# A change to a kernel

A Trainium2 kernel in raw Bass. Each change is traced through the code before it is run; then its result is given, and at the end why.

## The inputs

From the reference program:

~~~python
kernel_name = 'mk_adaln_d2_jaxref_r8_752cd1'
~~~

The reference program's inputs, by name, type and shape:

~~~text
L0_attn_x: float32 [4, 256, 256]
L0_attn_Wq: float32 [256, 2048]
L0_attn_Wk: float32 [256, 2048]
L0_attn_Wv: float32 [256, 2048]
L0_attn_Wz: float32 [256, 2048]
L0_attn_Wa: float32 [256, 16]
L0_attn_Wb: float32 [256, 16]
L0_attn_conv_q_w: float32 [2048, 4]
L0_attn_conv_k_w: float32 [2048, 4]
L0_attn_conv_v_w: float32 [2048, 4]
L0_attn_norm_w: float32 [2048]
L0_attn_Wout: float32 [2048, 256]
L0_ffn_lut: float32 [16]
L0_ffn_gate_idx: int32 [688, 256]
L0_ffn_up_idx: int32 [688, 256]
L0_ffn_down_idx: int32 [256, 688]
L0_c: float32 [4, 256]
L0_wmod: float32 [256, 1536]
L1_attn_wq_codes: float32 [256, 2048]
L1_attn_wq_scales: float32 [8, 2048]
L1_attn_bq: float32 [2048]
L1_attn_wk_codes: float32 [256, 2048]
L1_attn_wk_scales: float32 [8, 2048]
L1_attn_bk: float32 [2048]
L1_attn_wv_codes: float32 [256, 2048]
L1_attn_wv_scales: float32 [8, 2048]
L1_attn_bv: float32 [2048]
L1_attn_wo_codes: float32 [2048, 256]
L1_attn_wo_scales: float32 [64, 256]
L1_attn_bo: float32 [256]
L1_ffn_norm_w: float32 [256]
L1_ffn_gate_w: float32 [32, 256]
L1_ffn_w13: float32 [32, 256, 256]
L1_ffn_w2: float32 [32, 128, 256]
L1_ffn_shared_gate_w: float32 [256, 128]
L1_ffn_shared_up_w: float32 [256, 128]
L1_ffn_shared_down_w: float32 [128, 256]
L1_c: float32 [4, 256]
L1_wmod: float32 [256, 1536]
~~~

## The kernel

This version passes the check below. Parts that the changes do not touch are left out, as marked.

~~~python
from contextlib import ExitStack
import concourse.bass as bass
from concourse import mybir
ALU = mybir.AluOpType
ACT = mybir.ActivationFunctionType
AX = mybir.AxisListType
F32 = mybir.dt.float32
F32R = mybir.dt.float32r
I32 = mybir.dt.int32
U32 = mybir.dt.uint32
P = 128
B, S, D = 4, 256, 256
T = B * S
KC = D // P
NT = T // P
H, HD, TAPS = 16, 128, 4
# ... lines 17 to 20 left out
UPC = KC * INTER
LUTC = 2 * UPC + MT * D
LW = LUTC // H
LTURN = LUT // 2
# ... lines 25 to 30 stand in the diff
assert LW * H == LUTC and HD == P
C_ID, C_ONE, C_INV, C_STRICT, C_MASK, C_SEAM, C_COS, C_SIN, C_IOTA, C_TOK = 0, 128, 256, 384, 512, 640, 643, 899, 1155, 1187
C_SEL = 1195
# ... lines 34 to 43 stand in the diff
    def norm(tag, step, k=KC - 1):
        order = [t for t in ("n0", "r0", "n1", "n2", "n3", "n4")
                 if t not in {"mean": "r0 n4", "centred": "r0 n4", "scaled": "r0 n4", "out": "r0 n4", "sq": "r0", "var": "r0", "rows": "r0", "rows_sb": "r0"}
                 .get(step, "").split()]
# ... lines 48 to 53 stand in the diff
        with nc.sbuf_tensor(name, [P, cols], F32) as t:
            plain = t[:, :]
        return plain, sb(name + "_r", cols, F32R)
    with ctx:
        psum = ctx.enter_context(nc.psum_tensor("psum", [P, 8 * 512], F32))[:, :]
        def bank(i, n=512):
            return psum[:, i * 512:i * 512 + n]
# ... lines 61 to 66 stand in the diff
        iota_e, tok_id = cst[:, C_IOTA:C_IOTA + E], cst[:, C_TOK:C_TOK + NT]
        small = sb("small", 680)
        used = [0]
        def few(n):
            v = small[:, used[0]:used[0] + n]
            used[0] += n
            assert used[0] <= 640
            return v
        mod = [few(6 * KC * B), few(6 * KC * B)]
        msgn, mabs = few(6 * KC * B), few(6 * KC * B)
        stat, rstd, neg_half = few(NT), few(NT), few(2 * NT)
        ct = [few(KC * B), few(KC * B)]
        a_tok, a_head = few(H * NT), few(NT)
        ssq_s, rqk0, rqk1 = few(2 * NT), few(2 * NT), few(2 * NT)
        rqk = [rqk0, rqk1]
# ... lines 82 to 88 stand in the diff
        def carve(*sizes, base=0, of=arena):
            o, v = base, []
            for n in sizes:
                v.append(of[:, o:o + n])
                o += n
            assert o <= ARENA, o
            return v
# ... lines 96 to 108 left out
        ln_c, ln_sq, ln_b, rb, gsb, hsb0, hsb1, post_idx, post_tmp = carve(KC * T, KC * T, T, T, T, T, T, LPOST, 4 * LPOST)
# ... lines 110 to 115 left out
        pt_h, pt_l = carve(4 * 512, 4 * 512, base=11 * T, of=arena_r)
        code, scl, w10, w11 = carve(QKV, QKV, QKV, QKV, base=15 * T)
        wqh0, wqh1, wql0, wql1 = carve(QK, QK, QK, QK, base=15 * T + 4 * QKV, of=arena_r)
        (wo_c,) = carve(H * D, base=15 * T + 4 * QKV + 4 * QK)
        (wo_s,) = carve(H * D, base=9 * T)
# ... lines 121 to 136 stand in the diff
            return v.rearrange("p (b s) -> p b s", b=B)
        def by_tile(v, n=P):
            return v.rearrange("p (i t) -> p i t", t=n)
        def over_cols(v, n):
            return v.unsqueeze(2).broadcast_to([P, v.shape[1], n])
        def over_tiles(v, n):
            return v.unsqueeze(1).broadcast_to([P, n, v.shape[1]])
# ... lines 144 to 148 left out
        def mean_pe(pe, tag, changed=None):
# ... lines 150 to 155 left out
            i.then_inc(norm(tag, "mean")[0], 1)
        def select(i):
            return cst[:, C_SEL + 2 * NT - 1 - i:C_SEL + 4 * NT - 1 - i]
        def var_pe(pe, tag):
            for k in range(KC):
                pe.wait_ge(*norm(tag, "sq", k))
# ... lines 162 to 164 left out
            i.then_inc(norm(tag, "rows")[0], 1)
            pe.wait_ge(*norm(tag, "rows_sb"))
            nc.tensor.transpose(bank(3)[:, 0:2 * NT], ln_b[0:2 * NT, 0:P], ident[0:2 * NT, 0:2 * NT])\
                .then_inc(norm(tag, "var")[0], 1)
# ... lines 169 to 225 left out
        def slot(i):
            return psum[:, i * T:i * T + T]
# ... lines 228 to 246 left out
        def since(h, n):
            return not isinstance(h, int) or h >= n
# ... lines 249 to 251 left out
        def _(sp):
# ... lines 253 to 259 left out
            sp.dma_start(lut, a["lut"].broadcast_to([P, LUT])).then_inc(sg("in_lut"), 16)
            sp.dma_start(pre_idx.bitcast(I32), a["idx_pre"]).then_inc(sg("in_idx"), 16)
# ... lines 262 to 267 left out
            def lut_out(h, hh):
                sp.wait_ge(sg("a0_lut_add"), LTURN * (h + 1))
                sp.dma_start(lut_w[:, bass.ds(LPRE + hh * LW, LW)], lacc).then_inc(sg("a0_lut_out"), 16)
            def turn(h, hh, par, ahead):
                if since(h, 1):
                    sp.wait_ge(sg("a0_gm"), h)
                sp.dma_start(gate[:, 0:T], b_rows[bass.ds(h, 1), :].broadcast_to([P, T])).then_inc(sg("a0_b"), 16)
# ... lines 275 to 280 left out
                if ahead:
                    sp.wait_ge(sg("a0_z"), h + 1)
                    sp.dma_start(wh[par], a["w_qkvz"][h + 2]).then_inc(sg(f"a0_w{par}"), 16)
                if par == 1:
                    lut_out(h, hh)
# ... lines 286 to 291 stand in the diff
                turn(2 * i, i, 0, True)
                turn(2 * i + 1, i, 1, True)
            turn(H - 2, H // 2 - 1, 0, False)
            turn(H - 1, H // 2 - 1, 1, False)
            sp.wait_ge(sg("a0_z"), H)
            sp.wait_ge(sg("a0_lut_out"), 16 * (H // 2))
            sp.dma_start(wout, a["w_out"]).then_inc(sg("in_wout"), 16)
            sp.wait_ge(sg("a0_gT_sb"), H)
            sp.dma_start(post_idx.bitcast(I32), a["idx_post"]).then_inc(sg("in_idx"), 16)
            sp.wait_ge(sg("lut_post_dve"), LUT - 1)
            sp.wait_ge(sg("lut_post_pool"), LUT - 1)
            sp.wait_ge(sg("attn_out"), KC)
# ... lines 304 to 310 left out
            for g in range(4):
                sp.dma_start(wo_s[32 * g:32 * g + 32, :], a["wo_scales"][g:g + 1, :].broadcast_to([32, H * D]))\
                    .then_inc(sg("in_wo"), 16)
# ... lines 314 to 351 stand in the diff
            sp.wait_ge(sg("out_written"), 16 * KC)
        @block.tensor
        def _(pe):
# ... lines 355 to 370 left out
            def by_halves(dst, w_h, w_l, x_h, x_l, start, stop):
                nc.tensor.matmul(dst, w_l, x_h, start=start, stop=False, skip_group_check=True)
                nc.tensor.matmul(dst, w_h, x_l, start=False, stop=False, skip_group_check=True)
                return nc.tensor.matmul(dst, w_h, x_h, start=False, stop=stop, skip_group_check=True)
            pe.wait_ge(*norm("n0", "out"))
# ... lines 376 to 393 left out
            def turn(h, hh, par, st):
# ... lines 395 to 459 left out
                if 2 in st:
# ... lines 461 to 463 left out
                    for i in range(NT):
                        o = slot(1)[:, i * P:i * P + P]
                        m = nc.tensor.matmul(o, A[:, i * P:i * P + P], v_tok[:, i * P:i * P + P], start=True, stop=(i % 2 == 0),
                                             skip_group_check=True)
# ... lines 468 to 588 left out
            pe.wait_ge(sg("in_lo"), KC)
# ... lines 590 to 596 left out
            pe.wait_ge(sg("xr"), 1)
            for t in range(NT):
                for k in range(KC):
# ... lines 600 to 660 stand in the diff
            for l in range(2):
                nc.scalar.activation(ct[l], ct[l], ACT.Silu).then_inc(sg("silu_c"), 1)
            square_act(act, "n0", ln_c, ("n0", "centred"))
            act.wait_ge(sg("ba_ps"), 1)
            nc.scalar.activation(ba_sb, psum[0:2 * H, 4 * 512:4 * 512 + T], ACT.Copy).then_inc(sg("ba_sb"), 1)
            def turn(h, hh, par, st):
                def cw(w, j):
                    return par_in[:, bass.ds(M_CW + (w * H + h) * TAPS + j, 1)]
                def silu_and_tap(w, s, dst):
# ... lines 670 to 672 left out
                    nc.scalar.activation(by_batch(u[s])[:, :, PAD:PAD + S], by_batch(slot({"q": 0, "k": 1, "v": 0}[s])),
                                         ACT.Silu).then_inc(sg("a0_silu_" + s), 1)
                    act.wait_ge(sg("a0_silu_" + s), h + 1)
                    if s == "v":
                        if since(h, 2):
                            act.wait_ge(sg("a0_vT"), h - 1)
                    elif since(h, 1):
                        act.wait_ge(sg("a0_sw_" + s), 32 * h)
                        act.wait_ge(sg("a0_rc_" + s), h)
                        act.wait_ge(sg("a0_sq_" + s), h)
                    nc.scalar.activation(by_batch(dst), by_batch(u[s])[:, :, 0:S], ACT.Copy, scale=cw(w, 0))\
# ... lines 684 to 690 stand in the diff
                    act.wait_ge(sg("a0_gT"), h - 1)
                    nc.scalar.activation(G[:, bass.ds((h - 2) * T, T)], psum[:, 4 * 512:4 * 512 + T], ACT.Copy,
                                         scale=par_in[:, bass.ds(M_NW + h - 2, 1)]).then_inc(sg("a0_gT_sb"), 1)
                if 1 in st:
# ... lines 695 to 701 left out
                    act.wait_ge(sg("a0_z"), h + 1)
                    if since(h, 2):
                        act.wait_ge(sg("a0_gT"), h - 1)
                    nc.scalar.activation(sz[par], slot(1), ACT.Silu).then_inc(sg("a0_silu_z"), 1)
                    act.wait_ge(sg("a0_ab"), h + 1)
                    nc.scalar.activation(gate, gate, ACT.Tanh, scale=0.5).then_inc(sg("a0_tanh"), 1)
                if 2 in st:
                    act.wait_ge(sg("a0_vT"), h)
                    if since(h, 2):
                        act.wait_ge(sg("a0_o"), h - 1)
                    act.wait_ge(sg("a0_rqk"), h)
# ... lines 713 to 716 left out
                    m.then_inc(sg("a0_v_tok"), 1)
                    act.wait_ge(sg("a0_o"), h)
                    if since(h, 2):
                        act.wait_ge(sg("a0_sqo"), h - 1)
# ... lines 721 to 738 left out
            def turn1(h, hh, par, st):
# ... lines 740 to 752 left out
                def pt_upper(b):
                    act.wait_ge(sg("a1_T"), 4 * (h - 1) + b + 1)
                    nc.scalar.activation(pt_h[:, b * 512:b * 512 + 512], bank(6 + b % 2), ACT.Copy).then_inc(sg("a1_pt_hi"), 1)
                if 1 in st:
                    act.wait_ge(sg("a1_wmul"), h + 1)
                    nc.scalar.activation(w1_h[par], w1[par][:, 0:QK], ACT.Copy).then_inc(sg("a1_w_hi"), 1)
# ... lines 759 to 777 left out
                if 1 in st:
                    act.wait_ge(sg("a1_v"), h + 1)
                    nc.scalar.activation(v_h[par], slot(0), ACT.Copy).then_inc(sg("a1_hi"), 1)
            for k in range(KC):
                act.wait_ge(*norm("n2", "out", k))
                nc.scalar.activation(chunk(hh_h, k), chunk(h_t, k), ACT.Copy).then_inc(sg("in_hi"), 1)
# ... lines 784 to 825 stand in the diff
                dve.wait_ge(sg("mod_ps"), l + 1)
                n = KC * B
                done = sg("mod")
                nc.vector.tensor_copy(mod[l], bank(6 + l)[:, 0:6 * n]).then_inc(done, 1)
                dve.wait_ge(done, 4 * l + 1)
# ... lines 831 to 836 left out
                i.then_inc(done, 1)
                dve.wait_ge(done, 4 * l + 2)
# ... lines 839 to 841 left out
                i.then_inc(done, 1)
                dve.wait_ge(done, 4 * l + 3)
# ... lines 844 to 846 left out
                i.then_inc(done, 1)
                dve.wait_ge(done, 4 * l + 4)
# ... lines 849 to 910 left out
                    nc.vector.tensor_tensor(A, psum[:, 4 * 512:4 * 512 + BAND], gm, ALU.mult).then_inc(sg("a0_A"), 1)
# ... lines 912 to 973 left out
            def turn1(h, hh, par, st):
# ... lines 975 to 991 left out
                def lower(n, dst, src, upper, bias=None):
                    dve.wait_ge(sg("a1_hi"), 3 * h + n)
                    if bias is None:
                        m = nc.vector.tensor_tensor(dst, src, upper.bitcast(F32), ALU.subtract)
                    else:
                        m = nc.vector.scalar_tensor_tensor(dst, src, par_in[:, bass.ds(M_BQKV + bias, 1)], upper.bitcast(F32),
                                                           ALU.add, ALU.subtract)
                    m.then_inc(sg("a1_lo"), 1)
# ... lines 1000 to 1025 left out
                if 2 in st:
                    dve.wait_ge(sg("a1_o"), h)
                    nc.vector.tensor_scalar(G[:, bass.ds((h - 1) * T, T)], slot(1), par_in[:, bass.ds(M_BQKV + 2 * H + h - 1, 1)],
                                            None, ALU.add).then_inc(sg("a1_o_sb"), 1)
            turns1(dve, turn1)
            for k in range(KC):
                dve.wait_ge(sg("attn_out"), KC + k + 1)
# ... lines 1033 to 1040 left out
            dve.wait_ge(*norm("n4", "spread"))
            for k in range(KC):
                i = nc.vector.scalar_tensor_tensor(chunk(xr, k), chunk(h_t, k), par_in[:, M_RMS + k:M_RMS + k + 1],
                                                   psum[:, 4 * 512:4 * 512 + T], ALU.mult, ALU.mult)
            i.then_inc(sg("xr"), 1)
            link, step = sg("moe_link"), [0]
            def done(ins):
# ... lines 1048 to 1060 stand in the diff
            for t in range(NT):
                i = nc.vector.max(m8[:, t * 8:t * 8 + 8], ex[:, t * E:t * E + E])
            done(i)
            for t in range(NT):
# ... lines 1065 to 1124 stand in the diff
                pool.wait_ge(sg("lut_tmp"), j + 1)
                if j > 1:
                    pool.wait_ge(sg("lut_pre"), j - 1)
                nc.gpsimd.tensor_tensor(lut_w[:, 0:LPRE], pre_tmp[:, 0:LPRE] if j == 1 else lut_w[:, 0:LPRE],
                                        pre_tmp[:, j * LPRE:j * LPRE + LPRE], ALU.add).then_inc(sg("lut_pre"), 1)
            pool.wait_ge(*norm("n0", "out"))
# ... lines 1131 to 1133 left out
            i.then_inc(sg("pool_set"), 1)
            pool.wait_ge(sg("a_sb"), 1)
            pool.wait_ge(sg("in_cst"), 16)
            def turn(h, hh, par, st):
# ... lines 1138 to 1141 left out
                def add(js):
                    for j in js:
# ... lines 1144 to 1146 left out
                        if j == 1 and par == 0:
                            if since(h, 1):
                                pool.wait_ge(sg("a0_lut_out"), 16 * hh)
                            nc.gpsimd.tensor_tensor(lacc, lt[0], lt[1], ALU.add).then_inc(sg("a0_lut_add"), 2)
                        else:
                            pool.wait_ge(sg("a0_lut_add"), LTURN * h + j)
                            nc.gpsimd.tensor_tensor(lacc, lacc, lt[j], ALU.add).then_inc(sg("a0_lut_add"), 1)
                if 1 in st:
                    nc.gpsimd.tensor_copy(a_head, a_tok[:, bass.ds(h * NT, NT)]).then_inc(sg("a0_a"), 1)
# ... lines 1156 to 1161 left out
                    nc.gpsimd.tensor_tensor(blocks(gate), blocks(gate), over_cols(a_head, P), ALU.mult).then_inc(sg("a0_ab"), 1)
# ... lines 1163 to 1167 left out
                    nc.gpsimd.tensor_tensor(rqk[1 - par], ssq_s, neg_half, ALU.pow).then_inc(sg("a0_rqk"), 1)
                if 1 in st:
                    for j, s in enumerate("qk"):
                        pool.wait_ge(sg("a0_conv_" + s), 3 * h + 3)
                        if since(h, 1):
                            pool.wait_ge(sg("a0_S"), h)
# ... lines 1174 to 1185 left out
            def weights(h, par):
# ... lines 1187 to 1189 left out
                nc.gpsimd.tensor_tensor(w1[par], code, scl, ALU.mult).then_inc(sg("a1_wmul"), 1)
# ... lines 1191 to 1196 left out
            nc.gpsimd.tensor_tensor(wo_c, wo_c, wo_s, ALU.mult).then_inc(sg("a1_womul"), 1)
            rstd_pool(pool, "n2")
            weights_lower(0, 0)
            weights(1, 1)
            weights_lower(1, 1)
            with pool.Fori(1, H // 2) as i:
                for par in range(2):
# ... lines 1204 to 1241 stand in the diff
    from concourse.bass_utils import run_bass_kernel_spmd as _run
    x = {k: np.asarray(v) for k, v in inputs.items()}
    def rows(w):
        return np.ascontiguousarray(w.reshape(-1, P, w.shape[1]).transpose(1, 0, 2)).reshape(P, -1)
# ... lines 1246 to 1299 left out
    code_rows = nc.dram_tensor("code_rows", (NE, T), F32, kind="Internal").ap()
# ... lines 1301 to 1304 left out
~~~

## The check

Each version is built for the chip and then run in the instruction-level simulator with its race detector on. The run must end, and the outputs must be finite and agree with the reference within bounds. A version can fail by a data race, a semaphore race, a deadlock, NaN or inf, wrong values, a read of memory that it has not written, or a refusal by the build. The simulator fills memory that was never written with NaN and refuses most reads of bytes that still belong to an earlier tile.

## Change 1, to the kernel above

~~~diff
--- before.py
+++ after.py
@@ -25,6 +25,11 @@
 LPRE, LPOST = 2 * LW, 6 * LW
 E, TOPK, CAP = 32, 4, 256
 NE = E + 1
+ROW = D + E
+SLOTS = E * CAP
+NOWHERE = 1 << 20
+RING, WRING = 6, 4
+HALF = CAP // 2
 QKV = 3 * KC * P
 EW = 3 * D
 SCALE = float(HD) ** -0.5
@@ -34,10 +39,18 @@
 C_ALL = C_SEL + 4 * NT - 1
 M_CW, M_NW, M_WBA, M_BQKV, M_BO, M_RMS, M_GW = 0, 192, 208, 272, 320, 322, 324
 M_ALL = 324 + KC * E
+REUSED = {"moe_T": "a0_q", "moe_xT_0": "a0_k", "moe_xT_1": "a0_v", "moe_up_0": "a0_z", "moe_up_1": "a0_S", "moe_act": "a0_A",
+          "moe_silu": "a0_o", "moe_eo_0": "a0_g", "moe_eo_1": "a0_gT", "moe_down": "a0_vT", "moe_xt": "a0_v_tok",
+          "moe_sh_up": "a0_tanh", "moe_mask": "a0_gm", "moe_count": "a0_rqk", "moe_sum": "a0_ab", "moe_xt_ps": "a0_gT_sb",
+          "moe_sh_down": "a0_sqo", "moe_y0": "a0_silu_q", "moe_wov": "a0_silu_k", "moe_slot": "a0_silu_v",
+          "moe_dst": "a0_silu_z"}
 def build(nc, a, out, b_rows, code_rows):
     ctx = ExitStack()
+    slot_rows = nc.dram_tensor("slot_rows", (SLOTS, ROW), F32, kind="Internal").ap()
+    out_rows = nc.dram_tensor("out_rows", (T * TOPK, D), F32, kind="Internal").ap()
     named = {}
     def sg(name):
+        name = REUSED.get(name, name)
         if name not in named:
             named[name] = ctx.enter_context(nc.semaphore(name))
         return named[name]
@@ -48,6 +61,12 @@
         if step in ("centred", "sq", "scaled", "out"):
             return sg("norm_" + step), order.index(tag) * KC + k + 1
         return sg("norm_" + step), order.index(tag) + 1
+    def at(name, n):
+        return sg(name), n + (H if name in REUSED else 0)
+    def rows_back(t):
+        if t < RING:
+            return sg(f"moe_xb{t}"), 16 * (-(-(E - t) // RING) + 1)
+        return sg(f"moe_w{t - RING}"), 16 * (E // WRING + 1)
     def sb(name, cols, dt=F32):
         return ctx.enter_context(nc.sbuf_tensor(name, [P, cols], dt))[:, :]
     def twice(name, cols):
@@ -61,6 +80,7 @@
         x_t, h_t = sb("x_t", KC * T), sb("h_t", KC * T)
         cst, par_in = sb("cst", C_ALL), sb("par_in", M_ALL)
         lut_w, lut_w_r = twice("lut_w", LUTC)
+        nowhere, nil = sb("nowhere", ROW), sb("nil", D)
         ident, ones, inv_d = cst[:, C_ID:C_ID + P], cst[:, C_ONE:C_ONE + P], cst[:, C_INV:C_INV + P]
         strict, mask, seam = cst[:, C_STRICT:C_STRICT + P], cst[:, C_MASK:C_MASK + P], cst[:, C_SEAM:C_SEAM + PAD]
         cos_t, sin_t = cst[:, C_COS:C_COS + S], cst[:, C_SIN:C_SIN + S]
@@ -82,7 +102,7 @@
         ss_all = few(H * NT)
         nmax, rsum, rinv = few(8), few(8), few(8)
         lut = few(LUT)
-        a_star = few(2)
+        tok4 = few(NT)
         ARENA = 25408
         arena, arena_r = twice("arena", ARENA)
         G, halves = twice("G", H * T)
@@ -121,16 +141,23 @@
         hh_h, hh_l = lut_w_r[:, 0:KC * T], lut_w_r[:, KC * T:2 * KC * T]
         q_h, q_l, v_h, v_l = [qh0, qh1], [ql0, ql1], [vh0, vh1], [vl0, vl1]
         prob, w1, w1_h, w1_l = [p0, p1], [w10, w11], [wqh0, wqh1], [wql0, wql1]
-        (xr, we0, we1, cb0, cb1, sg0, sg1, aa0, aa1, ov, code_t, oh, lg, ex, mk, eqs, pos, tot, m8, mi, mif) = carve(
-            KC * T, EW, EW, T, T, T, T, T, T, T, T, NT * E, NT * E, NT * E, NT * E, NT * E, NT * E, NT * E,
-            NT * 8, NT * 8, NT * 8, base=5 * T)
-        we, code_b, sgl, aa = [we0, we1], [cb0, cb1], [sg0, sg1], [aa0, aa1]
-        xr_h, xr_l = halves[:, 0:KC * T], halves[:, KC * T:2 * KC * T]
-        aa_h = [halves[:, (2 * KC + i) * T:(2 * KC + i + 1) * T] for i in range(2)]
-        aa_l = [halves[:, (2 * KC + 2 + i) * T:(2 * KC + 3 + i) * T] for i in range(2)]
-        eh = [halves[:, (2 * KC + 4) * T + i * EW:(2 * KC + 4) * T + i * EW + EW] for i in range(2)]
-        el = [halves[:, (2 * KC + 4) * T + (2 + i) * EW:(2 * KC + 4) * T + (3 + i) * EW] for i in range(2)]
-        t_star = small[0:1, 640:640 + NE].bitcast(I32)
+        (xr, we0, we1, we2, we3) = carve(KC * T, EW, EW, EW, EW, base=5 * T)
+        we = [we0, we1, we2, we3]
+        moe_tiles = carve(*[2 * ROW] * RING, *[2 * CAP] * 2, *[CAP] * 4, *[2 * D] * RING, T, D, base=10 * T)
+        xb, moe_tiles = moe_tiles[:RING], moe_tiles[RING:]
+        xT, sgl, aa, eo = moe_tiles[0:2], moe_tiles[2:4], moe_tiles[4:6], moe_tiles[6:6 + RING]
+        wov_t, over = moe_tiles[6 + RING:]
+        (eqall, prod, lg, ex, mk, rank, val, far, m8, mi, mif, slot_f, slot_i, w4, mx, sm) = carve(
+            TOPK * NT * E, TOPK * NT * E, *[NT * E] * 6, NT * 8, NT * 8, NT * 8, NT * TOPK, NT * TOPK, NT * TOPK, NT, NT,
+            base=10 * T + RING * 2 * ROW + 4 * CAP + 4 * CAP + RING * 2 * D + T + D)
+        def carve_g(o, *sizes):
+            v = []
+            for n in sizes:
+                v.append(G[:, o:o + n])
+                o += n
+            assert o <= H * T
+            return v
+        wsh, sgs, aas, y0, xt, o4 = carve_g(0, EW, T, T, KC * T, NT * ROW, NT * TOPK * D)
         def chunk(t, k):
             return t[:, k * T:(k + 1) * T]
         def by_batch(v):
@@ -286,6 +313,11 @@
                     if ahead:
                         sp.wait_ge(sg("a0_lut_tmp"), LTURN * (h + 1))
                         sp.dma_start(lidx_i, a["idx"][hh + 1]).then_inc(sg("a0_idx"), 16)
+                sp.dma_start(slot_rows.rearrange("(h p r) c -> h p r c", h=H, p=P)[h],
+                             nowhere.unsqueeze(1).broadcast_to([P, SLOTS // (H * P), ROW])).then_inc(sg("moe_fill"), 16)
+                sp.dma_start(out_rows.rearrange("(h p r) c -> h p r c", h=H, p=P)[h],
+                             nil.unsqueeze(1).broadcast_to([P, T * TOPK // (H * P), D])).then_inc(sg("moe_fill"), 16)
+            sp.wait_ge(sg("pool_fill"), 1)
             turn(0, 0, 0, True)
             turn(1, 0, 1, True)
             with sp.Fori(1, H // 2 - 1) as i:
@@ -314,38 +346,38 @@
             with sp.Fori(1, H) as h:
                 sp.wait_ge(sg("a1_wmul"), h)
                 load1(h)
-            def load_up(e, par):
-                sp.dma_start(we[par][:, 0:2 * D], a["w_moe"][e][:, 0:2 * D]).then_inc(sg(f"moe_w13_{par}"), 16)
-            def load_down(e, par):
-                sp.dma_start(we[par][:, 2 * D:EW], a["w_moe"][e][:, 2 * D:EW]).then_inc(sg(f"moe_w2_{par}"), 16)
-            def load_code(e, par):
-                sp.dma_start(code_b[par], code_rows[bass.ds(e, 1), :].broadcast_to([P, T])).then_inc(sg(f"moe_c{par}"), 16)
             sp.wait_ge(sg("a1_o"), H)
-            for e in range(2):
-                load_up(e, e)
-                load_down(e, e)
-            sp.wait_ge(sg("moe_codeT"), 1)
-            sp.dma_start(code_rows, code_t[0:NE, :]).then_inc(sg("code_rows"), 16)
-            sp.wait_ge(sg("code_rows"), 16)
-            for e in range(2):
-                load_code(e, e)
-            for e in range(2):
-                sp.wait_ge(sg("moe_w13_lo"), e + 1)
-                load_up(e + 2, e)
-            def load_e(e, par, ahead=True):
-                sp.wait_ge(sg("moe_act"), 2 * (e - 1))
-                load_code(e, par)
-                sp.wait_ge(sg("moe_w2_lo"), e - 1)
-                load_down(e, par)
-                if ahead:
-                    sp.wait_ge(sg("moe_w13_lo"), e + 1)
-                    load_up(e + 2, par)
-            with sp.Fori(1, NE // 2 - 1) as i:
-                load_e(2 * i, 0)
-                load_e(2 * i + 1, 1)
-            load_e(NE - 3, 0)
-            load_e(NE - 2, 1, ahead=False)
-            load_e(NE - 1, 0, ahead=False)
+            for e in range(WRING):
+                sp.dma_start(we[e], a["w_moe"][e]).then_inc(sg(f"moe_w{e}"), 16)
+            sp.wait_ge(sg("attn_out"), 2 * KC)
+            sp.dma_start(wsh, a["w_moe"][E]).then_inc(sg("moe_wsh"), 16)
+            def load_rows(e):
+                sp.dma_start(xb[e % RING].rearrange("p (r c) -> p r c", c=ROW),
+                             slot_rows[e * CAP:(e + 1) * CAP, :].rearrange("(r p) c -> p r c", p=P))\
+                    .then_inc(sg(f"moe_xb{e % RING}"), 16)
+            sp.wait_ge(*at("moe_in", 16 * NT * TOPK))
+            for e in range(RING):
+                load_rows(e)
+            for e in range(E):
+                sp.wait_ge(*at(f"moe_eo_{e % 2}", e // 2 + 1))
+                if e >= 2:
+                    sp.wait_ge(*at(f"moe_over{e % 2}", 16 * (e // 2)))
+                sp.dma_start(code_rows[e:e + 1, 0:D], eo[e % RING][P - 1:P, D:2 * D]).then_inc(sg(f"moe_over{e % 2}"), 16)
+                if e + WRING < E:
+                    sp.wait_ge(*at("moe_down", e + 1))
+                    sp.dma_start(we[e % WRING], a["w_moe"][e + WRING]).then_inc(sg(f"moe_w{e % WRING}"), 16)
+                if e >= 2 and e - 2 + RING < E:
+                    sp.wait_ge(*at(f"moe_sc{(e - 2) % RING}", 32 * ((e - 2) // RING + 1)))
+                    load_rows(e - 2 + RING)
+            for r in range(2):
+                sp.wait_ge(*at(f"moe_over{r}", 16 * (E // 2)))
+            for r in range(RING):
+                sp.wait_ge(*at(f"moe_sc{r}", 32 * (-(-(E - r) // RING))))
+            sp.dma_start(over[0:E, :], code_rows[0:E, 0:D]).then_inc(sg("in_over"), 16)
+            for t in range(NT):
+                sp.dma_start(o4[:, t * TOPK * D:(t + 1) * TOPK * D],
+                             out_rows[t * P * TOPK:(t + 1) * P * TOPK, :].rearrange("(p j) c -> p (j c)", j=TOPK))\
+                    .then_inc(rows_back(t)[0], 16)
             for k in range(KC):
                 sp.wait_ge(sg("y_out"), k + 1)
                 sp.dma_start(out[:, k * T:(k + 1) * T], chunk(x_t, k)).then_inc(sg("out_written"), 16)
@@ -600,61 +632,86 @@
                     i = nc.tensor.matmul(bank(4)[:, t * E:t * E + E], xr[:, k * T + t * P:k * T + t * P + P],
                                          par_in[:, M_GW + k * E:M_GW + k * E + E], start=(k == 0), stop=(k == KC - 1))
             i.then_inc(sg("moe_logits"), 1)
-            pe.wait_ge(sg("in_hi"), KC + 1)
-            pe.wait_ge(sg("in_lo"), KC + 1)
-            def up_e(e, par):
-                pe.wait_ge(sg("moe_w13_hi"), e + 1)
-                pe.wait_ge(sg("moe_w13_lo"), e + 1)
-                for j, (ready, done) in enumerate((("moe_silu", "moe_g"), ("moe_gu", "moe_u"))):
-                    if since(e, 1):
-                        pe.wait_ge(sg(ready), e)
-                    for n in range(2):
-                        for k in range(KC):
-                            w, c = slice(k * D + j * P, k * D + j * P + P), slice(k * T + n * 512, k * T + n * 512 + 512)
-                            i = by_halves(slot(j)[:, n * 512:n * 512 + 512], eh[par][:, w], el[par][:, w], xr_h[:, c], xr_l[:, c],
-                                          k == 0, k == KC - 1)
-                    i.then_inc(sg(done), 1)
-            up_e(0, 0)
-            pe.wait_ge(sg("moe_mask"), 1)
-            nc.tensor.matmul(bank(5)[:, 0:NT * E], strict, mk, start=True, stop=True)
-            nc.tensor.matmul(bank(6)[:, 0:NT * E], ones, mk, start=True, stop=True).then_inc(sg("moe_count"), 1)
-            pe.wait_ge(sg("moe_oh"), 1)
             for t in range(NT):
-                i = nc.tensor.matmul(bank(7)[0:1, 0:E], tok_id[:, t:t + 1], oh[:, t * E:t * E + E], start=(t == 0), stop=(t == NT - 1))
-            i.then_inc(sg("moe_star_ps"), 1)
-            pe.wait_ge(sg("moe_code"), 1)
+                for k in range(KC):
+                    i = nc.tensor.transpose(bank(t // 2)[:, (t % 2) * D + k * P:(t % 2) * D + k * P + P],
+                                            xr[:, k * T + t * P:k * T + t * P + P], ident)
+                if t % 2:
+                    i.then_inc(sg("moe_xt_ps"), 1)
+            pe.wait_ge(*at("moe_wsh", 16))
+            for j in range(2):
+                pe.wait_ge(*at("moe_xt", 2 * j + 2))
+                for n in range(2):
+                    for k in range(KC):
+                        i = nc.tensor.matmul(bank(2 * j + n), wsh[:, k * D + j * P:k * D + j * P + P],
+                                             xr[:, k * T + n * 512:k * T + n * 512 + 512], start=(k == 0), stop=(k == KC - 1))
+                i.then_inc(sg("moe_sh_up"), 1)
+            pe.wait_ge(*at("moe_mask", 1))
+            for s in range(NT):
+                i = nc.tensor.matmul(bank(5)[:, s * E:NT * E], ones if s else strict, mk[:, 0:(NT - s) * E], start=(s == 0),
+                                     stop=(s == NT - 1), skip_group_check=True)
+            i.then_inc(sg("moe_count"), 1)
+            pe.wait_ge(*at("moe_wov", 1))
             for t in range(NT):
-                i = nc.tensor.transpose(psum[0:E, 4 * 512 + t * P:4 * 512 + t * P + P],
-                                        ex[:, t * E:t * E + E], ident)
-            i.then_inc(sg("moe_codeT_ps"), 1)
-            def down_e(e, par, first=False, last=False):
-                pe.wait_ge(sg("moe_w2_hi"), e + 1)
-                pe.wait_ge(sg("moe_w2_lo"), e + 1)
-                pe.wait_ge(sg("moe_hi"), e + 1)
-                pe.wait_ge(sg("moe_lo"), e + 1)
+                i = nc.tensor.transpose(psum[0:E, 6 * 512 + t * P:6 * 512 + t * P + P], far[:, t * E:t * E + E], ident)
+            i.then_inc(sg("moe_wov_ps"), 1)
+            pe.wait_ge(*at("moe_sh_act", 1))
+            for m in range(KC):
+                for n in range(2):
+                    i = nc.tensor.matmul(bank(2 * m + n), wsh[:, 2 * D + m * P:2 * D + m * P + P], aas[:, n * 512:n * 512 + 512],
+                                         start=True, stop=True)
+                i.then_inc(sg("moe_sh_down"), 1)
+            def turn_rows(e):
+                pe.wait_ge(*at(f"moe_xb{e % RING}", 16 * (e // RING + 1)))
+                if e >= 2:
+                    pe.wait_ge(*at(f"moe_xT_{e % 2}", e // 2))
+                for k in range(KC):
+                    for r in range(2):
+                        i = nc.tensor.transpose(bank(e % 2)[:, k * CAP + r * P:k * CAP + r * P + P],
+                                                xb[e % RING][:, r * ROW + k * P:r * ROW + k * P + P], ident)
+                i.then_inc(sg("moe_T"), 1)
+            def up_e(e):
+                pe.wait_ge(*at(f"moe_w{e % WRING}", 16 * (e // WRING + 1)))
+                pe.wait_ge(*at(f"moe_xT_{e % 2}", e // 2 + 1))
+                if e >= 2:
+                    pe.wait_ge(*at("moe_act", e - 1))
+                for j in range(2):
+                    for k in range(KC):
+                        i = nc.tensor.matmul(bank(2 + 2 * (e % 2) + j)[:, 0:CAP],
+                                             we[e % WRING][:, k * D + j * P:k * D + j * P + P],
+                                             xT[e % 2][:, k * CAP:(k + 1) * CAP], start=(k == 0), stop=(k == KC - 1))
+                    i.then_inc(sg(f"moe_up_{j}"), 1)
+            def down_e(e):
+                pe.wait_ge(*at("moe_act", e + 1))
+                if e >= 2:
+                    pe.wait_ge(*at(f"moe_eo_{e % 2}", e // 2))
+                for r in range(2):
+                    i = nc.tensor.matmul(bank(6 + e % 2)[:, r * D:(r + 1) * D], aa[e % 2][:, r * P:(r + 1) * P],
+                                         we[e % WRING][:, 2 * D:EW], start=True, stop=True)
+                i.then_inc(sg("moe_down"), 1)
+            pe.wait_ge(*at("moe_y0", KC))
+            pe.wait_ge(*at("moe_wov_sb", 1))
+            turn_rows(0)
+            turn_rows(1)
+            up_e(0)
+            for e in range(E):
+                if e + 2 < E:
+                    turn_rows(e + 2)
+                if e + 1 < E:
+                    up_e(e + 1)
+                down_e(e)
+            pe.wait_ge(sg("in_over"), 16)
+            for m in range(KC):
+                for n in range(2):
+                    nc.tensor.matmul(bank(2 * m + n), over[0:E, m * P:m * P + P], wov_t[0:E, n * 512:n * 512 + 512],
+                                     start=True, stop=False, skip_group_check=True)
+            for t in range(NT):
+                pe.wait_ge(*at("moe_sum", TOPK * (t + 1)))
                 for m in range(KC):
-                    for n in range(2):
-                        w, c = slice(2 * D + m * P, 2 * D + m * P + P), slice(n * 512, n * 512 + 512)
-                        i = by_halves(bank(4 + 2 * m + n), eh[par][:, w], el[par][:, w], aa_h[par][:, c], aa_l[par][:, c],
-                                      first, last)
-                    if last or m == KC - 1:
-                        i.then_inc(sg("moe_down"), 1)
-            up_e(1, 1)
-            up_e(2, 0)
-            pe.wait_ge(sg("moe_codeT"), 1)
-            pe.wait_ge(sg("moe_star"), 1)
-            down_e(0, 0, first=True)
-            up_e(3, 1)
-            down_e(1, 1)
-            with pe.Fori(2, NE // 2) as i:
-                up_e(2 * i, 0)
-                down_e(2 * i - 2, 0)
-                up_e(2 * i + 1, 1)
-                down_e(2 * i - 1, 1)
-            up_e(NE - 1, 0)
-            down_e(NE - 3, 0)
-            down_e(NE - 2, 1)
-            down_e(NE - 1, 0, last=True)
+                    i = nc.tensor.matmul(psum[:, m * T + t * P:m * T + t * P + P],
+                                         o4[:, t * TOPK * D + m * P:t * TOPK * D + m * P + P], ident,
+                                         start=False, stop=(t % 4 == 3), skip_group_check=True)
+            i.then_inc(sg("moe_routed"), 1)
         @block.scalar
         def _(act):
             act.wait_ge(sg("in_c"), 32)
@@ -684,7 +741,7 @@
                         .then_inc(sg("a0_tap_" + s), 1)
                 if 1 in st:
                     if not since(h, 1):
-                        act.wait_ge(sg("pool_set"), 3)
+                        act.wait_ge(sg("pool_set"), 2)
                         act.wait_ge(sg("in_par"), 16)
                     silu_and_tap(0, "q", cq)
                 if 3 in st:
@@ -784,42 +841,39 @@
             turns1(act, turn1)
             square_act(act, "n3", ln_c, ("n3", "centred"))
             square_act(act, "n4", h_t, ("n3", "out"))
-            def upper_13(e, par, hh):
-                act.wait_ge(sg(f"moe_w13_{par}"), 16 * (hh + 1))
-                if since(e, 2):
-                    act.wait_ge(sg("moe_u"), e - 1)
-                nc.scalar.activation(eh[par][:, 0:2 * D], we[par][:, 0:2 * D], ACT.Copy).then_inc(sg("moe_w13_hi"), 1)
-            act.wait_ge(sg("attn_out"), 2 * KC)
-            upper_13(0, 0, 0)
-            upper_13(1, 1, 0)
-            act.wait_ge(sg("xr"), 1)
-            nc.scalar.activation(xr_h, xr, ACT.Copy).then_inc(sg("in_hi"), 1)
-            act.wait_ge(sg("moe_shifted"), 1)
+            act.wait_ge(*at("moe_shifted", 1))
             nc.scalar.activation(ex, lg, ACT.Exp).then_inc(sg("moe_exp"), 1)
-            act.wait_ge(sg("moe_codeT_ps"), 1)
-            act.wait_ge(sg("pool_set"), 4)
-            nc.scalar.activation(code_t[0:E, :], psum[0:E, 4 * 512:4 * 512 + T], ACT.Copy).then_inc(sg("moe_codeT"), 1)
-            def expert(e, par, hh, ahead=True):
-                act.wait_ge(sg("moe_g"), e + 1)
-                if since(e, 2):
-                    act.wait_ge(sg("moe_gu"), e - 1)
-                nc.scalar.activation(sgl[par], slot(0), ACT.Silu).then_inc(sg("moe_silu"), 1)
-                act.wait_ge(sg(f"moe_w2_{par}"), 16 * (hh + 1))
-                if since(e, 2):
-                    act.wait_ge(sg("moe_down"), e - 1)
-                nc.scalar.activation(eh[par][:, 2 * D:EW], we[par][:, 2 * D:EW], ACT.Copy).then_inc(sg("moe_w2_hi"), 1)
-                act.wait_ge(sg("moe_act"), 2 * (e + 1))
-                nc.scalar.activation(aa_h[par], aa[par], ACT.Copy).then_inc(sg("moe_hi"), 1)
-                if ahead:
-                    upper_13(e + 2, par, hh + 1)
-            expert(0, 0, 0)
-            expert(1, 1, 0)
-            with act.Fori(1, NE // 2 - 1) as i:
-                expert(2 * i, 0, i)
-                expert(2 * i + 1, 1, i)
-            expert(NE - 3, 0, NE // 2 - 1)
-            expert(NE - 2, 1, NE // 2 - 1, ahead=False)
-            expert(NE - 1, 0, NE // 2, ahead=False)
+            for i in range(NT // 2):
+                act.wait_ge(*at("moe_xt_ps", i + 1))
+                nc.scalar.activation(by_tile(xt, ROW)[:, 2 * i:2 * i + 2, 0:D], by_tile(bank(i), D), ACT.Copy)\
+                    .then_inc(sg("moe_xt"), 1)
+            act.wait_ge(*at("moe_sh_up", 1))
+            nc.scalar.activation(sgs, slot(0), ACT.Silu).then_inc(sg("moe_sh_silu"), 1)
+            act.wait_ge(*at("moe_wov_ps", 1))
+            nc.scalar.activation(wov_t[0:E, :], psum[0:E, 6 * 512:6 * 512 + T], ACT.Copy).then_inc(sg("moe_wov_sb"), 1)
+            def rows_e(e):
+                act.wait_ge(*at("moe_T", e + 1))
+                if e >= 2:
+                    act.wait_ge(*at("moe_up_1", e - 1))
+                nc.scalar.activation(xT[0], bank(0), ACT.Copy).then_inc(sg("moe_xT_0"), 1)
+            def silu_e(e):
+                act.wait_ge(*at("moe_up_0", e + 1))
+                if e >= 2:
+                    act.wait_ge(*at("moe_act", e - 1))
+                nc.scalar.activation(sgl[e % 2], bank(2 + 2 * (e % 2))[:, 0:CAP], ACT.Silu).then_inc(sg("moe_silu"), 1)
+            rows_e(0)
+            silu_e(0)
+            for e in range(E):
+                if e % 2 == 0 and e + 2 < E:
+                    rows_e(e + 2)
+                if e + 1 < E:
+                    silu_e(e + 1)
+                if e % 2:
+                    act.wait_ge(*at("moe_down", e + 1))
+                    if e >= RING:
+                        act.wait_ge(*at(f"moe_over{e % 2}", 16 * ((e - RING) // 2 + 1)))
+                        act.wait_ge(*at(f"moe_sc{e % RING}", 32 * (e // RING)))
+                    nc.scalar.activation(eo[e % RING], bank(7), ACT.Copy).then_inc(sg("moe_eo_1"), 1)
         @block.vector
         def _(dve):
             def modulation(l):
@@ -1048,13 +1102,20 @@
                 step[0] += 1
                 ins.then_inc(link, 1)
                 dve.wait_ge(link, step[0])
-            v3 = {"lg": by_tile(lg, E), "ex": by_tile(ex, E), "mk": by_tile(mk, E), "eq": by_tile(eqs, E), "pos": by_tile(pos, E)}
-            mx, sm = m8[:, 0:NT], m8[:, NT:2 * NT]
-            dve.wait_ge(sg("moe_logits"), 1)
+            v3 = {"lg": by_tile(lg, E), "ex": by_tile(ex, E), "mk": by_tile(mk, E), "rank": by_tile(rank, E),
+                  "val": by_tile(val, E)}
+            eq4, prod4 = (v.rearrange("p (j t e) -> p j t e", j=TOPK, e=E) for v in (eqall, prod))
+            m8v = by_tile(m8, 8)[:, :, 0:TOPK]
+            w4v = by_tile(w4, TOPK)
+            def over_choices(v):
+                return v.rearrange("p (t e) -> p t e", e=E).unsqueeze(1).broadcast_to([P, TOPK, NT, E])
+            nc.vector.tensor_scalar(tok4, tok_id, float(TOPK), None, ALU.mult)
+            nc.vector.tensor_scalar(far[:, 0:E], iota_e, float(CAP), None, ALU.mult)
+            dve.wait_ge(*at("moe_logits", 1))
             done(nc.vector.tensor_reduce(mx, by_tile(bank(4, NT * E), E), AX.X, ALU.max))
             nc.vector.tensor_tensor(v3["lg"], by_tile(bank(4, NT * E), E), over_cols(mx, E), ALU.subtract)\
                 .then_inc(sg("moe_shifted"), 1)
-            dve.wait_ge(sg("moe_exp"), 1)
+            dve.wait_ge(*at("moe_exp", 1))
             done(nc.vector.tensor_reduce(sm, v3["ex"], AX.X, ALU.add))
             done(nc.vector.reciprocal(sm, sm))
             done(nc.vector.tensor_tensor(v3["ex"], v3["ex"], over_cols(sm, E), ALU.mult))
@@ -1065,60 +1126,81 @@
                 i = nc.vector.max_index(mi.bitcast(U32)[:, t * 8:t * 8 + 8], m8[:, t * 8:t * 8 + 8], ex[:, t * E:t * E + E])
             done(i)
             done(nc.vector.tensor_copy(mif, mi.bitcast(U32)))
-            for j in range(TOPK):
-                dst = v3["mk"] if j == 0 else v3["eq"]
-                done(nc.vector.tensor_tensor(dst, over_tiles(iota_e, NT), over_cols(by_tile(mif, 8)[:, :, j], E), ALU.is_equal))
-                if j:
-                    done(nc.vector.tensor_tensor(mk, mk, eqs, ALU.add))
-            nc.vector.tensor_scalar(tot, mk, 1.0, None, ALU.mult).then_inc(sg("moe_mask"), 1)
+            done(nc.vector.tensor_tensor(eq4, iota_e.unsqueeze(1).unsqueeze(1).broadcast_to([P, TOPK, NT, E]),
+                                         by_tile(mif, 8)[:, :, 0:TOPK].rearrange("p t j -> p j t").unsqueeze(3)
+                                         .broadcast_to([P, TOPK, NT, E]), ALU.is_equal))
+            nc.vector.tensor_reduce(v3["mk"], eq4.rearrange("p j t e -> p t e j"), AX.X, ALU.add).then_inc(sg("moe_mask"), 1)
+            dve.wait_ge(*at("moe_mask", 1))
+            done(nc.vector.tensor_tensor(prod4, eq4, iota_e[:, 0:TOPK].unsqueeze(2).unsqueeze(3).broadcast_to([P, TOPK, NT, E]),
+                                         ALU.mult))
+            done(nc.vector.tensor_reduce(v3["rank"], prod4.rearrange("p j t e -> p t e j"), AX.X, ALU.add))
+            nc.vector.tensor_tensor(by_tile(xt.bitcast(I32), ROW)[:, :, D:ROW], v3["rank"], over_cols(tok4, E), ALU.add)\
+                .then_inc(sg("moe_dst"), 1)
+            done(nc.vector.tensor_reduce(sm, m8v, AX.X, ALU.add))
+            done(nc.vector.reciprocal(sm, sm))
+            nc.vector.tensor_tensor(w4v, m8v, over_cols(sm, TOPK), ALU.mult)
+            dve.wait_ge(*at("moe_mask", 1))
             done(nc.vector.tensor_tensor(ex, ex, mk, ALU.mult))
-            done(nc.vector.tensor_reduce(sm, v3["ex"], AX.X, ALU.add))
-            done(nc.vector.reciprocal(sm, sm))
             done(nc.vector.tensor_tensor(v3["ex"], v3["ex"], over_cols(sm, E), ALU.mult))
-            dve.wait_ge(sg("moe_count"), 1)
-            done(nc.vector.tensor_copy(tot, bank(6, NT * E)))
-            for t in range(1, NT - 1):
-                done(nc.vector.tensor_tensor(tot[:, t * E:t * E + E], tot[:, t * E:t * E + E], tot[:, (t - 1) * E:t * E], ALU.add))
-            nc.vector.tensor_copy(pos[:, 0:E], bank(5)[:, 0:E])
-            done(nc.vector.tensor_tensor(pos[:, E:NT * E], bank(5)[:, E:NT * E], tot[:, 0:(NT - 1) * E], ALU.add))
-            nc.vector.scalar_tensor_tensor(oh, pos, float(CAP - 1), mk, ALU.is_equal, ALU.mult).then_inc(sg("moe_oh"), 1)
-            done(nc.vector.tensor_scalar(eqs, pos, float(CAP), -2.0, ALU.is_ge, ALU.mult))
-            nc.vector.scalar_tensor_tensor(ex, eqs, 1.0, ex, ALU.add, ALU.mult).then_inc(sg("moe_code"), 1)
-            dve.wait_ge(sg("pool_set"), 2)
-            dve.wait_ge(sg("moe_star_ps"), 1)
-            done(nc.vector.tensor_copy(t_star[:, 0:E], bank(7)[0:1, 0:E]))
-            nc.vector.tensor_scalar(m8, m8, 1.0, None, ALU.mult).then_inc(sg("moe_star"), 1)
-            def expert(e, par, hh):
-                dve.wait_ge(sg("moe_u"), e + 1)
-                dve.wait_ge(sg("moe_silu"), e + 1)
-                dve.wait_ge(sg(f"moe_c{par}"), 16 * (hh + 1))
-                if since(e, 2):
-                    dve.wait_ge(sg("moe_lo"), e - 1)
-                nc.vector.tensor_tensor(aa[par], slot(1), sgl[par], ALU.mult).then_inc(sg("moe_gu"), 1)
-                star = dve.value_load(t_star[0:1, bass.ds(e, 1)], min_val=0, max_val=T - 1)
-                dve.wait_ge(sg("moe_gu"), e + 1)
-                nc.vector.tensor_copy(a_star[:, 0:1], aa[par][:, bass.ds(star, 1)]).then_inc(sg("moe_star_sb"), 1)
-                dve.wait_ge(sg("moe_star_sb"), e + 1)
-                nc.vector.tensor_scalar(ov, code_b[par], 0.0, a_star[:, 0:1], ALU.min, ALU.mult)
-                nc.vector.scalar_tensor_tensor(aa[par], code_b[par], 0.0, aa[par], ALU.max, ALU.mult).then_inc(sg("moe_act"), 1)
-                dve.wait_ge(sg("moe_act"), 2 * e + 1)
-                nc.vector.tensor_tensor(aa[par], aa[par], ov, ALU.subtract).then_inc(sg("moe_act"), 1)
-            expert(0, 0, 0)
-            expert(1, 1, 0)
-            with dve.Fori(1, NE // 2) as i:
-                expert(2 * i, 0, i)
-                expert(2 * i + 1, 1, i)
-            expert(NE - 1, 0, NE // 2)
-            for k in range(KC):
-                dve.wait_ge(sg("moe_down"), NE + k)
-                nc.vector.tensor_tensor(chunk(ln_c, k), psum[:, (4 + 2 * k) * 512:(6 + 2 * k) * 512], chunk(h_t, k), ALU.add)\
-                    .then_inc(sg("y"), 1)
+            dve.wait_ge(*at("moe_count", 1))
+            count = bank(5, NT * E)
+            done(nc.vector.tensor_tensor(v3["val"], by_tile(count, E), far[:, 0:E].unsqueeze(1).broadcast_to([P, NT, E]), ALU.add))
+            done(nc.vector.tensor_scalar(rank, count, float(CAP), float(NOWHERE), ALU.is_ge, ALU.mult))
+            done(nc.vector.tensor_tensor(val, val, rank, ALU.add))
+            done(nc.vector.tensor_tensor(prod4, eq4, over_choices(val), ALU.mult))
+            done(nc.vector.tensor_reduce(slot_f.rearrange("p (j t) -> p j t", j=TOPK), prod4, AX.X, ALU.add))
+            nc.vector.tensor_copy(slot_i.bitcast(I32), slot_f).then_inc(sg("moe_slot"), 1)
+            nc.vector.scalar_tensor_tensor(far, count, float(CAP), ex, ALU.is_ge, ALU.mult).then_inc(sg("moe_wov"), 1)
+            dve.wait_ge(*at("moe_sh_up", 2))
+            dve.wait_ge(*at("moe_sh_silu", 1))
+            nc.vector.tensor_tensor(aas, slot(1), sgs, ALU.mult).then_inc(sg("moe_sh_act"), 1)
+            for k in range(KC):
+                dve.wait_ge(*at("moe_sh_down", k + 1))
+                nc.vector.tensor_tensor(chunk(y0, k), slot(k), chunk(h_t, k), ALU.add).then_inc(sg("moe_y0"), 1)
+            def rows_e(e):
+                dve.wait_ge(*at("moe_T", e + 1))
+                if e >= 2:
+                    dve.wait_ge(*at("moe_up_1", e - 1))
+                nc.vector.tensor_copy(xT[1], bank(1)).then_inc(sg("moe_xT_1"), 1)
+            def act_e(e):
+                dve.wait_ge(*at("moe_up_1", e + 1))
+                dve.wait_ge(*at("moe_silu", e + 1))
+                if e >= 2:
+                    dve.wait_ge(*at("moe_down", e - 1))
+                nc.vector.tensor_tensor(aa[e % 2], bank(3 + 2 * (e % 2))[:, 0:CAP], sgl[e % 2], ALU.mult)\
+                    .then_inc(sg("moe_act"), 1)
+            rows_e(1)
+            act_e(0)
+            for e in range(E):
+                if e % 2 and e + 2 < E:
+                    rows_e(e + 2)
+                if e + 1 < E:
+                    act_e(e + 1)
+                if e % 2 == 0:
+                    dve.wait_ge(*at("moe_down", e + 1))
+                    if e >= RING:
+                        dve.wait_ge(*at(f"moe_over{e % 2}", 16 * ((e - RING) // 2 + 1)))
+                        dve.wait_ge(*at(f"moe_sc{e % RING}", 32 * (e // RING)))
+                    nc.vector.tensor_copy(eo[e % RING], bank(6)).then_inc(sg("moe_eo_0"), 1)
+            for t in range(NT):
+                rows = o4[:, t * TOPK * D:(t + 1) * TOPK * D]
+                dve.wait_ge(*rows_back(t))
+                nc.vector.tensor_scalar(rows[:, 0:D], rows[:, 0:D], w4[:, t * TOPK:t * TOPK + 1], None, ALU.mult)\
+                    .then_inc(sg("moe_sum"), 1)
+                for j in range(1, TOPK):
+                    dve.wait_ge(*at("moe_sum", TOPK * t + j))
+                    nc.vector.scalar_tensor_tensor(rows[:, 0:D], rows[:, j * D:(j + 1) * D], w4[:, t * TOPK + j:t * TOPK + j + 1],
+                                                   rows[:, 0:D], ALU.mult, ALU.add).then_inc(sg("moe_sum"), 1)
+            dve.wait_ge(*at("moe_routed", 1))
+            for k in range(KC):
+                nc.vector.tensor_tensor(chunk(ln_c, k), slot(k), chunk(y0, k), ALU.add).then_inc(sg("y"), 1)
                 dve.wait_ge(sg("y"), 2 * KC + k + 1)
                 residual_dve(dve, "y_out", 1, GB, ln_c, k)
         @block.gpsimd
         def _(pool):
             nc.gpsimd.memset(neg_half, -0.5).then_inc(sg("pool_set"), 1)
-            nc.gpsimd.memset(small[0:1, 640:640 + NE].bitcast(I32), 0).then_inc(sg("pool_set"), 1)
+            nc.gpsimd.memset(nil, 0.0)
+            nc.gpsimd.memset(nowhere.bitcast(I32), NOWHERE).then_inc(sg("pool_fill"), 1)
             pool.wait_ge(sg("pool_set"), 1)
             rstd_pool(pool, "n0")
             for j in range(1, LUT):
@@ -1204,38 +1286,24 @@
                     weights(2 * i + par, par)
                     weights_lower(2 * i + par, par)
             rstd_pool(pool, "n3")
-            pool.wait_ge(*norm("n3", "out"))
-            nc.gpsimd.memset(code_t[E:NE, :], 1.0).then_inc(sg("pool_set"), 1)
-            pool.wait_ge(sg("pool_set"), 4)
             rstd_pool(pool, "n4")
-            def lower_13(e, par):
-                pool.wait_ge(sg("moe_w13_hi"), e + 1)
-                if since(e, 2):
-                    pool.wait_ge(sg("moe_u"), e - 1)
-                nc.gpsimd.tensor_tensor(el[par][:, 0:2 * D], we[par][:, 0:2 * D], eh[par][:, 0:2 * D].bitcast(F32), ALU.subtract)\
-                    .then_inc(sg("moe_w13_lo"), 1)
-            def lower(e, par, ahead=True):
-                pool.wait_ge(sg("moe_w2_hi"), e + 1)
-                if since(e, 2):
-                    pool.wait_ge(sg("moe_down"), e - 1)
-                nc.gpsimd.tensor_tensor(el[par][:, 2 * D:EW], we[par][:, 2 * D:EW], eh[par][:, 2 * D:EW].bitcast(F32),
-                                        ALU.subtract).then_inc(sg("moe_w2_lo"), 1)
-                pool.wait_ge(sg("moe_hi"), e + 1)
-                nc.gpsimd.tensor_tensor(aa_l[par], aa[par], aa_h[par].bitcast(F32), ALU.subtract).then_inc(sg("moe_lo"), 1)
-                if ahead:
-                    lower_13(e + 2, par)
-            lower_13(0, 0)
-            lower_13(1, 1)
-            pool.wait_ge(sg("in_hi"), KC + 1)
-            nc.gpsimd.tensor_tensor(xr_l, xr, xr_h.bitcast(F32), ALU.subtract).then_inc(sg("in_lo"), 1)
-            lower(0, 0)
-            lower(1, 1)
-            with pool.Fori(1, NE // 2 - 1) as i:
-                lower(2 * i, 0)
-                lower(2 * i + 1, 1)
-            lower(NE - 3, 0)
-            lower(NE - 2, 1, ahead=False)
-            lower(NE - 1, 0, ahead=False)
+            pool.wait_ge(*at("moe_fill", 2 * 16 * H))
+            pool.wait_ge(*at("moe_dst", 1))
+            pool.wait_ge(*at("moe_slot", 1))
+            for t in range(NT):
+                pool.wait_ge(*at("moe_xt", t // 2 + 1))
+                for j in range(TOPK):
+                    nc.gpsimd.indirect_dma_start(
+                        slot_rows, bass.IndirectOffsetOnAxis(slot_i.bitcast(I32)[:, j * NT + t:j * NT + t + 1], 0),
+                        xt[:, t * ROW:(t + 1) * ROW], None, bounds_check=SLOTS - 1, oob_is_err=False).then_inc(sg("moe_in"), 16)
+            for e in range(E):
+                pool.wait_ge(*at(f"moe_eo_{e % 2}", e // 2 + 1))
+                for r in range(2):
+                    c = r * ROW + D + e
+                    nc.gpsimd.indirect_dma_start(
+                        out_rows, bass.IndirectOffsetOnAxis(xb[e % RING].bitcast(I32)[:, c:c + 1], 0),
+                        eo[e % RING][:, r * D:(r + 1) * D], None, bounds_check=T * TOPK - 1, oob_is_err=False)\
+                        .then_inc(sg(f"moe_sc{e % RING}"), 16)
 def kernel(**inputs):
     import numpy as np
     import concourse.bacc as _bacc
~~~

### Trace

1. The diff, hunk by hunk.
- Constants: ROW=288, SLOTS=8192, NOWHERE=2^20, RING=6, WRING=4.
- REUSED maps moe names onto `a0_*` semaphores, and `at` adds H=16. `slot_rows` and `out_rows` are new DRAM tensors.
- New SBUF `nowhere` (288) and `nil` (256). `a_star` becomes `tok4` (8). Arena and G are carved again.
- SP: 32 fill DMAs, four weight buffers, a row ring, overflow rows, the gather back.
- PE: fp32 shared expert, counts in bank 5, expert pipeline in banks 0-7, final sum in banks 0-3.
- ACT and DVE: evacuations, routing, weighted sum. Pool: two memsets, 32 scatters in, 64 scatters out. `pool_set` target 3 becomes 2.

2. Space. Arena: 10T + 6*576 + 2*512 + 4*256 + 6*512 + 1024 + 256 = 20096, which equals the second carve's base. Adding 2*1024 + 6*256 + 3*64 + 3*32 + 16 = 3888 gives 23984, below 25408. G: 768+1024+1024+2048+2304+8192 = 15360, below 16384. `small` is 576 + LUT + 8 against 640, and LUT is left out. SBUF words that can be read: 4096+1226+388+680+25408+16384+544 = 48726, plus LUTC. The limit by the Trainium skill's SBUF page is about 208 KiB, or 53248 words, leaving 4522 for LUTC. `hh_l` needs LUTC of at least 4096. INTER and MT are left out, so the total cannot be formed. The margin is under 2 KiB at best, and this stays a risk.

3. Fill. `nil` is set by a memset with no increment, then `nowhere` carries `pool_fill`. Is `nil` finished when SP passes? Each Pool core serves its own partitions in order, and the second instruction completes only when all cores have finished, so it is. Each SP turn h writes 128*4 rows of `slot_rows` and 128*2 of `out_rows`; over 16 turns that is 8192 and 4096 rows. The total is 2*16*16 = 512, the value Pool waits for. `pool_set` now gets 1 from `neg_half` and 1 from the later `i.then_inc`, so 2 is right.

4. Reused semaphores. Printed waits use h+1 or H on `a0_z`, `a0_ab`, `a0_gT_sb` and `a0_o`, consistent with a final 16. Several of the other producers are left out. Every moe wait on a mapped name goes through `at`, so none misses the offset.

5. Weight buffers. we0-we3 occupy 7168-10240, and `wo_s` starts at 9216. Could a load land while Pool reads `wo_s`? The product `wo_c, wo_c, wo_s` precedes `weights(1, 1)`, SP waits on `a1_wmul` through its loop, then on `a1_o` H. Closed for the printed user. `wsh` in G waits for `attn_out` 2*KC.

6. Routing. `eq4` is [P,4,8,32], three free dimensions, as the three-pattern form allows. Count: s=0 starts bank 5 over 256 columns with `strict`; s=1..7 add `ones` times earlier tiles to columns s*32 onward, so tile t holds its prefix. `val` adds 256e and 2^20 where count is at least 256. `slot_f` column j*8+t matches Pool's `j * NT + t`. Column D+e of a row holds 4*token + j. Rows never filled hold 2^20 there, beyond 4095, so they are skipped. `done` orders `rank` and `prod` before reuse; `mk` is awaited by `moe_mask`.

7. Bank use before the experts. Row transposes fill banks 0-3, two tiles each. `sh_up` j=0 waits `moe_xt` 2 before banks 0-1, j=1 waits 4 before banks 2-3. `sh_down` waits `moe_sh_act`, after slot(1) was read and after `sgs` was made from slot(0). Overflow weights sit in banks 6-7 and leave by `moe_wov_sb`. The experts start after both `moe_y0` and `moe_wov_sb`.

8. Expert pipeline. PE: T(0), T(1), up(0); e=0: T(2), up(1), down(0). T(2) needs `moe_xT_0` 1, from ACT's `rows_e(0)`. up(2) needs `moe_act` 1, so banks 2-3 have been read. ACT's `rows_e(2)` needs `moe_up_1` 1. Middle, e=10: T(12) needs `moe_xb0` 48, loaded by SP at e=8 after `moe_sc0` 64, whose scatters follow expert 6's output. up(11) needs `moe_w3` 48, loaded at SP e=7 after `moe_down` 8. Last, e=31: down(31) needs `moe_eo_1` 15, from expert 29. No cycle.

9. Is `eo` overwritten while still in use? At e=6 DVE waits `moe_over0` 16 and `moe_sc0` 32, exactly expert 0's two scatters and its overflow DMA. At e=31 ACT waits `moe_over1` 208 and `moe_sc1` 160, covering expert 25. The `moe_sc` increments of successive rounds are ordered by these waits, those of `moe_over` by SP's own `moe_over` wait before each overflow DMA. Pool also reads indices from `xb`, and SP reloads only after `moe_sc`.

10. Gather back. For t=0, `rows_back` gives 16*7=112: loads 0,6,12,18,24,30 are six, plus this one. t=2 has five loads and 96. t=6 uses `moe_w0` 144: eight loads plus one. SP first waits all `moe_sc` totals and both `moe_over` totals of 256. Rows (p j) match 4*token + j. Dropped choices read the zero fill.

11. Final sum. Banks 0-3 get one start each from `over` times `wov_t`, 512 columns; the transposing matmuls then add into those columns with start=False. The PSUM rule of one `first_mm` per bank holds. `over` row e is slot 255 of expert e, eo partition 127 columns D:2D; `wov` is zero unless that slot was filled, and unfilled rows are finite. `moe_sum` reaches 4(t+1) before PE reads tile t.

12. Do the 32 scatters into `slot_rows` race with each other? Pool issues them without waits on `moe_in` between them, and DMA order is not guaranteed. The rows are distinct, since (expert, position) is unique and overflow is out of bounds, so no order is needed. How the detector treats index-dependent ranges is not visible.

13. Weighing: no printed line gives a race, a cycle or a wrong number. The riskiest access is the ring reuse of `xb` and `eo`, closed by `act.wait_ge(*at(f"moe_sc{e % RING}", 32 * (e // RING)))` and SP's matching wait. The remaining danger is a build refusal from the 2176 new SBUF bytes, which hidden constants decide. A pass is forecast, with that reservation.

Verdict before the run: it passes the check (chance of passing: 66 in 100).

### Result

The version passed the check. It also gave the right result on a Trainium2 chip.

## Why change 1 passed

A near version failed with a data race:

~~~text
PsumBankConflict: PSUM bank conflict (core 0): Activation READ(psum) and the earlier DVE READ(psum) both use PSUM bank 0, partitions 0-31, and nothing orders them: the earlier instruction is DVE instruction #1179 and engine Activation is only synchronized with DVE instructions through #1178.
Prior Instruction I-4649 : DVE TensorCopy wait:S[a0_q]>=17 out=[dt.float32@arena_set+13952:[[25408, 128], [1, 256]]] in=[dt.float32@psum_set+256:[[4096, 128], [1, 256]]]  update:S[a0_v]++1
[cut]
~~~

From that version to this one (the hunks that bear on the fault; 4 others are left out):

~~~diff
--- before.py
+++ after.py
@@ -670,11 +673,10 @@
             def up_e(e):
                 pe.wait_ge(*at(f"moe_w{e % WRING}", 16 * (e // WRING + 1)))
-                pe.wait_ge(*at("moe_xT_0", e + 1))
-                pe.wait_ge(*at("moe_xT_1", e + 1))
+                pe.wait_ge(*at(f"moe_xT_{e % 2}", e // 2 + 1))
                 if e >= 2:
                     pe.wait_ge(*at("moe_act", e - 1))
                 for j in range(2):
                     for k in range(KC):
-                        i = nc.tensor.matmul(bank(2 + e % 2)[:, j * CAP:(j + 1) * CAP],
+                        i = nc.tensor.matmul(bank(2 + 2 * (e % 2) + j)[:, 0:CAP],
                                              we[e % WRING][:, k * D + j * P:k * D + j * P + P],
                                              xT[e % 2][:, k * CAP:(k + 1) * CAP], start=(k == 0), stop=(k == KC - 1))
@@ -855,22 +856,23 @@
                 if e >= 2:
                     act.wait_ge(*at("moe_up_1", e - 1))
-                nc.scalar.activation(xT[e % 2][:, 0:CAP], bank(e % 2)[:, 0:CAP], ACT.Copy).then_inc(sg("moe_xT_0"), 1)
+                nc.scalar.activation(xT[0], bank(0), ACT.Copy).then_inc(sg("moe_xT_0"), 1)
             def silu_e(e):
                 act.wait_ge(*at("moe_up_0", e + 1))
                 if e >= 2:
                     act.wait_ge(*at("moe_act", e - 1))
-                nc.scalar.activation(sgl[e % 2], bank(2 + e % 2)[:, 0:CAP], ACT.Silu).then_inc(sg("moe_silu"), 1)
+                nc.scalar.activation(sgl[e % 2], bank(2 + 2 * (e % 2))[:, 0:CAP], ACT.Silu).then_inc(sg("moe_silu"), 1)
             rows_e(0)
-            rows_e(1)
             silu_e(0)
             for e in range(E):
-                if e + 2 < E:
+                if e % 2 == 0 and e + 2 < E:
                     rows_e(e + 2)
                 if e + 1 < E:
                     silu_e(e + 1)
-                act.wait_ge(*at("moe_down", e + 1))
-                if e >= RING:
-                    act.wait_ge(*at(f"moe_sc{e % RING}", 48 * (e // RING)))
-                nc.scalar.activation(eo[e % RING][:, 0:D], bank(6 + e % 2)[:, 0:D], ACT.Copy).then_inc(sg("moe_eo_0"), 1)
+                if e % 2:
+                    act.wait_ge(*at("moe_down", e + 1))
+                    if e >= RING:
+                        act.wait_ge(*at(f"moe_over{e % 2}", 16 * ((e - RING) // 2 + 1)))
+                        act.wait_ge(*at(f"moe_sc{e % RING}", 32 * (e // RING)))
+                    nc.scalar.activation(eo[e % RING], bank(7), ACT.Copy).then_inc(sg("moe_eo_1"), 1)
         @block.vector
         def _(dve):
@@ -1160,5 +1162,5 @@
                 if e >= 2:
                     dve.wait_ge(*at("moe_up_1", e - 1))
-                nc.vector.tensor_copy(xT[e % 2][:, CAP:2 * CAP], bank(e % 2)[:, CAP:2 * CAP]).then_inc(sg("moe_xT_1"), 1)
+                nc.vector.tensor_copy(xT[1], bank(1)).then_inc(sg("moe_xT_1"), 1)
             def act_e(e):
                 dve.wait_ge(*at("moe_up_1", e + 1))
@@ -1166,18 +1168,19 @@
                 if e >= 2:
                     dve.wait_ge(*at("moe_down", e - 1))
-                nc.vector.tensor_tensor(aa[e % 2], bank(2 + e % 2)[:, CAP:2 * CAP], sgl[e % 2], ALU.mult)\
+                nc.vector.tensor_tensor(aa[e % 2], bank(3 + 2 * (e % 2))[:, 0:CAP], sgl[e % 2], ALU.mult)\
                     .then_inc(sg("moe_act"), 1)
-            rows_e(0)
             rows_e(1)
             act_e(0)
             for e in range(E):
-                if e + 2 < E:
+                if e % 2 and e + 2 < E:
                     rows_e(e + 2)
                 if e + 1 < E:
                     act_e(e + 1)
-                dve.wait_ge(*at("moe_down", e + 1))
-                if e >= RING:
-                    dve.wait_ge(*at(f"moe_sc{e % RING}", 48 * (e // RING)))
-                nc.vector.tensor_copy(eo[e % RING][:, D:2 * D], bank(6 + e % 2)[:, D:2 * D]).then_inc(sg("moe_eo_1"), 1)
+                if e % 2 == 0:
+                    dve.wait_ge(*at("moe_down", e + 1))
+                    if e >= RING:
+                        dve.wait_ge(*at(f"moe_over{e % 2}", 16 * ((e - RING) // 2 + 1)))
+                        dve.wait_ge(*at(f"moe_sc{e % RING}", 32 * (e // RING)))
+                    nc.vector.tensor_copy(eo[e % RING], bank(6)).then_inc(sg("moe_eo_0"), 1)
             for t in range(NT):
                 rows = o4[:, t * TOPK * D:(t + 1) * TOPK * D]
~~~

The likeliest break is the expert pipeline's PSUM traffic, where ACT and DVE drain banks at the same time. The rule is on the Trainium skill's PSUM page and in the message: two engines may not touch one bank and quadrant at once, even both reading and even in disjoint columns.

Each drain has one owner here. ACT runs `nc.scalar.activation(xT[0], bank(0), ACT.Copy)` for even experts and DVE runs `nc.vector.tensor_copy(xT[1], bank(1))` for odd ones. The expert outputs are split likewise, bank 6 for DVE and bank 7 for ACT.

The near version gave ACT columns 0:CAP and DVE columns CAP:2*CAP of the same `bank(e % 2)`. For expert 0 both waited only on `moe_T`. The DVE instruction printed reads psum+256, waits `S[a0_q]>=17` and increments `a0_v`, which `REUSED` makes `moe_xT_1`: it is DVE's `rows_e(0)`. The ACT partner is not named; it is likely ACT's `rows_e(0)`.

The projections also moved apart, to `bank(2 + 2 * (e % 2) + j)`, so PE no longer writes j=1 into the bank ACT's Silu reads. That conflict in the old layout was not run to a message.

The trace in hindsight. The forecast was right. Steps 7 and 8 carried it, but they followed banks and waits without asking whether ACT and DVE read one bank at the same time. Step 13 named ring reuse as the riskiest access, while the near failure lay in the drains. One detail is false: step 4 lists `a0_o` among the waits of h+1 or H, while the printed waits on it use h - 1 and h; its conclusion stands. Steps 2 and 4 rested on left-out lines, LUTC and many `a0_*` producers. The pass settles in the simulator that the build had room, that the added offsets of 16 fit, and that step 12's scatters raised no race. The chip's right result was a separate run.

To carry over. When a change lets ACT and DVE drain matmul or transpose results side by side, list the PSUM bank of every concurrent access by engine. Disjoint columns of one bank and quadrant, and two reads, still conflict unless a wait orders them.
